# A change to a kernel

A Trainium2 kernel in raw Bass. Each change is traced through the code before it is run; then its result is given, and at the end why.

## The inputs

From the reference program:

~~~python
kernel_name = 'mk_macaron_d1_jaxref_r4_484ca6'
~~~

The reference program's inputs, by name, type and shape:

~~~text
L0_attn_x: float32 [32, 512, 256]
L0_attn_Wq: float32 [256, 256]
L0_attn_Wk: float32 [256, 256]
L0_attn_Wv: float32 [256, 256]
L0_attn_Wf: float32 [256, 256]
L0_attn_g_norm_w: float32 [64]
L0_attn_Wo: float32 [256, 256]
L0_ffn_m1: float32 [256, 64]
L0_ffn_m2: float32 [64, 16, 64]
L0_ffn_mb: float32 [16, 64]
L0_ffn_w1: float32 [256, 16, 64]
L0_ffn_w2: float32 [64, 16, 256]
L0_ffn_b2: float32 [256]
~~~

## The kernel

This version passes the check below. Parts that the changes do not touch are left out, as marked.

~~~python
from contextlib import ExitStack
import concourse.bass as bass
from concourse import mybir
P = 128
class Tile:
    def __init__(self, n0, base, tiles, i=None, unroll=2):
        self.n = n0 if i is None else i * unroll + n0
        self.row = self.n - base
        self.slot = n0 % 2
# ... lines 10 to 15 stand in the diff
        return not isinstance(self.n, int) or 0 <= self.n - lag < self.last
def after(eng, sem, tile, lag=0):
    if tile.has(lag):
        eng.wait_ge(sem, tile.n + (1 - lag))
def after_dma(eng, sems, tile, lag=0):
    if tile.has(lag):
# ... lines 22 to 28 stand in the diff
    high = max(o for _, o, _ in stages)
    def step(s, i=None):
        for stage, offset, extra in stages:
            if i is not None or 0 <= s + offset < tiles + extra:
                stage(Tile(base + s + offset, base, tiles, i, unroll))
    start = -(-(longest_lag - low) // unroll) * unroll
    trips = max((tiles - high - start) // unroll, 0)
    for s in range(-high, start):
        step(s)
    if trips:
        with eng.Fori(0, trips) as i:
            for s in range(unroll):
                step(start + s, i)
    for s in range(start + trips * unroll, tiles - low):
        step(s)
def build(nc, a, out, tiles, d_model, d_ff, d2, d_low, heads):
    f32, f16, bf16 = mybir.dt.float32, mybir.dt.float16, mybir.dt.bfloat16
# ... lines 46 to 48 left out
    KD = d_model // P
    KF = d_ff // P
    GROUPS = d_ff // d2
    BANK = 512
    EPS = 1e-5
    S_LOW = 64.0
    S_UP = 64.0
    S_DOWN = 16.0
    FFN_SCALE = 0.5 / (S_UP * S_DOWN)
# ... lines 58 to 60 left out
    HD = d_model // heads
    PAIRS = d_model // P
    CHUNKS = 4
    GATE = 1.0 / 8.0
    QK_SCALE = float(HD) ** -0.5
    MIDDLE = P // 2
    ctx = ExitStack()
    with ctx:
        def sb(name, shape, dt=f32):
            return ctx.enter_context(nc.sbuf_tensor(name, shape, dt))
        def sem(name):
            return ctx.enter_context(nc.semaphore(name))
        def pair(name):
            return [sem(f"{name}0"), sem(f"{name}1")]
        def four(name):
            return [sem(f"{name}{r}") for r in range(4)]
        def psum(scope, name, cols, dt=f32):
            return scope.enter_context(nc.psum_tensor(name, [P, cols], dt))
        ident16 = sb("ident16", [P, P], f16)
        far_ident = sb("far_ident", [P, P], bf16)
        w1_hl = sb("w1_hl", [P, 2, KD, d_ff], f16)
# ... lines 82 to 91 left out
        wqkfv_hl = sb("wqkfv_hl", [P, 2, KD, 4 * d_model], f16)
# ... lines 93 to 104 left out
        loaded = {n: sem(f"loaded_{n}") for n in names + ["b2", "wqkfv", "wo", "g"]}
        mb_rows_placed = sem("mb_rows_placed")
        ident_zeroed, ident_made = sem("ident_zeroed"), sem("ident_made")
        far_zeroed = sem("far_zeroed")
        consts_set = sem("consts_set")
        highs_made, lows_made = sem("highs_made"), sem("lows_made")
        mb_chain = sem("mb_chain")
        masks_zeroed, masks_made, wo_scaled = sem("masks_zeroed"), sem("masks_made"), sem("wo_scaled")
        with ExitStack() as staging:
            def st(name, shape, dt=f32):
                return staging.enter_context(nc.sbuf_tensor(name, shape, dt))
# ... lines 116 to 128 left out
            with nc.Block() as block:
                @block.sync
                def _(sp):
# ... lines 132 to 138 left out
                    sp.dma_start(mb_f[:, :], a["mb"].rearrange("(a x) y -> a (x y)", a=1)).then_inc(loaded["mb"], 16)
# ... lines 140 to 203 left out
                def _(act):
                    nc.scalar.preload_act_table_set("natural_log_exp_and_others")
                    act.wait_ge(loaded["m1"], 32)
                    nc.scalar.activation(m1_hl[:, 0], m1_f[:, :, :], ACT.Copy, scale=S_LOW).then_inc(highs_made, 1)
                    act.wait_ge(loaded["m2"], 32)
                    nc.scalar.activation(m2_high2[:, :], m2_f[:, :], ACT.Copy, scale=S_LOW).then_inc(highs_made, 1)
                    act.wait_ge(loaded["w1"], 16)
                    nc.scalar.activation(w1_hl[:, 0], w1_f[:, :, :], ACT.Copy, scale=S_UP).then_inc(highs_made, 1)
                    act.wait_ge(loaded["w2"], 32)
                    nc.scalar.activation(w2_hl[:, 0], w2_f[:, :, :], ACT.Copy, scale=S_DOWN).then_inc(highs_made, 1)
                    act.wait_ge(loaded["b2"], 16)
                    nc.scalar.activation(half_b2[:, :], b2_f[:, :], ACT.Copy, scale=0.5).then_inc(highs_made, 1)
                    act.wait_ge(loaded["wqkfv"], 64)
                    nc.scalar.activation(wqkfv_hl[:, 0], wqkfv_f[:, :, :, :].rearrange("p k n d -> p k (n d)"),
                                         ACT.Copy, scale=S_ATT).then_inc(highs_made, 1)
                    act.wait_ge(wo_scaled, 1)
                    nc.scalar.activation(wo_hl[:, 0], wo_f[:, :, :], ACT.Copy, scale=S_ATT).then_inc(highs_made, 1)
# ... lines 221 to 259 left out
        class Norm:
            def __init__(self, tag, x):
# ... lines 262 to 267 left out
                self.xn_hl = sb(f"{tag}_xn_hl", [P, 2, 2, d_model], f16)
                self.xT_hl = sb(f"{tag}_xT_hl", [P, 4, 2, KD, P], f16)
                self.loaded = pair(f"{tag}_x_loaded")
                self.stats_made, self.moments_made = sem(f"{tag}_stats_made"), sem(f"{tag}_moments_made")
# ... lines 272 to 278 stand in the diff
            def stats(self, dve, t, made=None):
                after(dve, self.centred, t, lag=2)
                after(dve, self.var_eps_made, t, lag=2)
                if made is None:
                    after_dma(dve, self.loaded, t)
                else:
                    after(dve, made, t)
                nc.vector.bn_stats(self.stats_sb[:, t.slot], self.x[:, t.slot]).then_inc(self.stats_made, 1)
# ... lines 287 to 290 left out
            def centre(self, pool, t):
# ... lines 292 to 297 left out
                                        ALU.pow).then_inc(self.rstd_made, 1)
                nc.gpsimd.tensor_tensor(self.xc[:, t.slot], self.x[:, t.slot],
                                        self.moments[:, t.slot, 0:1].broadcast_to([P, d_model]), ALU.subtract
                                        ).then_inc(self.centred, 1)
# ... lines 302 to 308 stand in the diff
                after(dve, self.high_made, t)
# ... lines 310 to 327 stand in the diff
                for lp, rp in ((0, 0), (0, 1), (1, 0)):
                    last = nc.tensor.matmul(dst, left(lp, k), right(rp, k), start=(k == 0 and lp == rp),
                                            stop=(k == blocks - 1 and lp == 1))
            return last
        def ffn_phase(src, dst, base, projected=None):
            src_t = src.rearrange("(t p) d -> t p d", p=P)
# ... lines 334 to 355 stand in the diff
                qkvf_stored = pair("qkvf_stored")
            low_hl = fb("low_hl", [P, 2, P], f16)
            runmax = fb("runmax", [P, d_ff])
            unpicked = fb("unpicked", [P, 2, d_ff], bf16)
            midT_hl = fb("midT_hl", [P, 2, 2, KF, P], f16)
            with nc.Block() as block:
                @block.sync
                def _(sp):
                    def load_residual(t):
                        after(sp, out_made, t, lag=2)
                        sp.dma_start(x_res[:, t.slot], src_t[t.row]).then_inc(res_loaded[t.slot], 16)
                    def store(t):
                        after(sp, out_made, t)
# ... lines 369 to 374 stand in the diff
                        stages += [(store_projected, -6)]
                    pipeline(sp, stages, tiles, base, UNROLL, LONGEST_LAG)
                    if projected is not None:
                        for s in range(2):
                            sp.wait_ge(qkvf_stored[s], 16 * tiles // 2)
                    for s in range(2):
                        sp.wait_ge(out_stored[s], 16 * (base + tiles) // 2)
                @block.gpsimd
                def _(pool):
# ... lines 384 to 387 left out
                    stages = [(add_bias, -1), (lambda t: norm.centre(pool, t), 5)]
                    if projected is not None:
                        stages += [(lambda t: norm2.centre(pool, t), -2)]
                    pipeline(pool, stages, tiles, base, UNROLL, LONGEST_LAG)
                @block.scalar
                def _(act):
# ... lines 394 to 400 stand in the diff
                        after(act, logits_done, t, lag=2)
# ... lines 402 to 429 stand in the diff
                    groups = runmax[:, :].rearrange("p (g d) -> p g d", g=GROUPS)
                    def first_max(t):
                        after(dve, logits_done, t)
                        nc.vector.tensor_tensor_scan(runmax[:, :], restart[:, :], logits_ps[:, :], FLOOR,
                                                     ALU.add, ALU.max).then_inc(runmax_made, 1)
                    def reached(t):
# ... lines 436 to 439 left out
                    def reject(t):
                        after(dve, step_made, t)
                        after(dve, mid_picked, t, lag=2)
                        nc.vector.tensor_tensor(
                            unpicked[:, t.slot].rearrange("p (g d) -> p g d", g=GROUPS),
                            step[:, :, 0:d2], step[:, :, 1:d2 + 1],
# ... lines 446 to 452 stand in the diff
                        after(dve, low_high_made, t)
                        nc.vector.tensor_tensor(low_hl[d_low:P, t.slot], low_ps[d_low:P, :],
                                                low_hl[d_low:P, t.slot], ALU.subtract).then_inc(low_low_made, 1)
                    def finish(t):
                        after(dve, res_done, t)
                        after(dve, res_biased, t)
                        after_dma(dve, out_stored, t, lag=2)
# ... lines 460 to 476 stand in the diff
                    def mask_logits(t):
                        after(pe, low_low_made, t)
                        after(pe, low_h1_made, t)
                        after(pe, runmax_made, t, lag=1)
                        for c in range(2):
                            cols = slice(c * BANK, (c + 1) * BANK)
                            nc.tensor.matmul(logits_ps[:, cols], low_hl[:, t.slot], m2_high2[:, cols],
                                             start=True, stop=False)
                            last = nc.tensor.matmul(logits_ps[:, cols], low_h1[:, t.slot], m2_low_mb[:, cols],
# ... lines 486 to 497 stand in the diff
                    def pick(t):
# ... lines 499 to 547 stand in the diff
            dst_t = dst.rearrange("(t p) d -> t p d", p=P)
            base, UNROLL, LONGEST_LAG = 0, 4, 6
            D = d_model
# ... lines 551 to 564 stand in the diff
            qkv = fb("qkv", [P, 4, 3, D])
            gate = fb("gate", [P, 4, D])
            absgate = fb("absgate", [P, 2, D])
# ... lines 568 to 575 left out
            decay_col = fb("decay_col", [P, 4, PAIRS])
            St = fb("St", [P, 4, D])
            kT_StT = fb("kT_StT", [P, 4, 2, PAIRS, P])
            PtT = fb("PtT", [P, 2, PAIRS, P])
            masked = fb("masked", [P, 2, 2, 2, PAIRS * P])
            logit = fb("logit", [P, 2, D])
# ... lines 582 to 588 left out
            o_raw = fb("o_raw", [P, 2, D])
# ... lines 590 to 598 left out
            S = {n: sem(n) for n in (
# ... lines 600 to 608 left out
            def heads_of(ap):
                return ap.rearrange("p (h m) -> p h m", h=heads)
            def pairs_of(ap):
                return ap.rearrange("p (a c) -> p a c", a=PAIRS)
# ... lines 613 to 616 left out
            def after_chunk(eng, sem, t, counted, lag=0):
                chunk = (t.chunk - lag) % CHUNKS
                if chunk in counted and t.has(lag):
                    seq = t.seq + (t.chunk - lag) // CHUNKS
                    eng.wait_ge(sem, seq * len(counted) + chunk - counted[0] + 1)
            def after_last_chunk(eng, sem, t, counted, lag):
                if (t.chunk - lag) % CHUNKS not in counted:
                    lag += 1
                after_chunk(eng, sem, t, counted, lag)
            with nc.Block() as block:
                @block.sync
                def _(sp):
                    def load_gate(t):
                        after(sp, S["gate_logsig"], t, lag=4)
                        sp.dma_start(gate[:, t.ring], projected[t.row, :, 3]).then_inc(gate_loaded[t.ring], 16)
                    def load_qkv(t):
                        after(sp, S["o_done"], t, lag=4)
                        sp.dma_start(qkv[:, t.ring], projected[t.row, :, 0:3]).then_inc(qkv_loaded[t.ring], 16)
                    def load_residual(t):
                        after(sp, S["att_res_added"], t, lag=2)
                        sp.dma_start(x_res[:, t.slot], src_t[t.row]).then_inc(res_loaded[t.slot], 16)
                    def store(t):
                        after(sp, S["att_res_added"], t)
                        sp.dma_start(dst_t[t.row], x_out[:, t.slot]).then_inc(out_stored[t.slot], 16)
                    pipeline(sp, [(load_residual, -3), (load_qkv, 2), (load_gate, 6), (store, -4)],
                             tiles, base, UNROLL, LONGEST_LAG)
                    for s in range(2):
                        sp.wait_ge(out_stored[s], 16 * tiles // 2)
# ... lines 645 to 679 left out
                def _(act):
                    nc.scalar.preload_act_table_set("natural_log_exp_and_others")
                    def gate_abs(t):
                        after_ring_dma(act, gate_loaded, t)
                        nc.scalar.activation(absgate[:, t.slot], gate[:, t.ring], ACT.Abs
                                             ).then_inc(S["gate_abs"], 1)
                    def gate_softplus(t):
# ... lines 687 to 702 left out
                    def exp_sums(t):
# ... lines 704 to 708 left out
                        nc.scalar.activation(expG[:, t.ring], G_ps, ACT.Exp).then_inc(S["expG_made"], 1)
                        if t.chunk:
                            after_chunk(act, S["decay_own_made"], t, LATER, lag=4)
                            nc.scalar.activation(decay_rows[:, t.ring], decay_ps, ACT.Exp
# ... lines 713 to 719 stand in the diff
                        after(act, S["B_done"], t, lag=4)
                        nc.scalar.activation(kT_StT[:, t.ring],
                                             bank_T[:, :].rearrange("p (n a t) -> p n a t", n=2, a=PAIRS),
                                             ACT.Copy).then_inc(S["T_made"], 1)
                    def softmax_exp(t):
# ... lines 725 to 727 left out
                        for h in range(heads):
                            cols = slice(h * HD, (h + 1) * HD)
                            last = nc.scalar.activation(prob[:, t.slot, cols], logit[:, t.slot, cols], ACT.Exp,
                                                        bias=minus_top[:, t.slot, h:h + 1],
                                                        accum_out=total[:, t.slot, h:h + 1])
                        last.then_inc(S["prob_made"], 1)
                    def evacuate_PtT(t):
                        after(act, S["PtT_done"], t)
                        after(act, S["o_done"], t, lag=2)
                        nc.scalar.activation(PtT[:, t.slot], pairs_of(PtT_ps), ACT.Copy).then_inc(S["PtT_made"], 1)
                    def square(t):
# ... lines 739 to 742 left out
                    def o_high(t):
                        after(act, S["o_norm_made"], t)
                        after(act, S["oT_done"], t, lag=2)
                        nc.scalar.activation(o_hl[:, t.slot, 0], o_norm[:, t.slot], ACT.Copy
                                             ).then_inc(S["o_high_made"], 1)
                    def evacuate_oT(t):
# ... lines 749 to 756 stand in the diff
                def _(dve):
                    def gate_logsig(t):
                        after(dve, S["gate_ln"], t)
                        after(dve, S["gate_low"], t, lag=2)
                        after(dve, S["keep_made"], t, lag=2)
                        nc.vector.scalar_tensor_tensor(logsig[:, t.slot], gate[:, t.ring], 0.0, lnone[:, t.slot],
                                                       ALU.min, ALU.subtract).then_inc(S["gate_logsig"], 1)
# ... lines 764 to 770 left out
                    def mask_AB(t):
                        has_A, has_B = t.has(0), t.has(2)
                        which = slice(0 if has_A else 1, 2 if has_B else 1)
# ... lines 774 to 778 left out
                        nc.vector.tensor_tensor(
                            masked[:, t.slot, :, which].rearrange("p z b (a t) -> p z (b a) t", a=PAIRS),
                            pair_ps[:, :, which].rearrange("p z b (a t) -> p z (b a) t", a=PAIRS),
                            causal[:, :].rearrange("p (z b t) -> p z b t", z=1, b=1
                                                   ).broadcast_to([P, 2, count * PAIRS, P]),
                            ALU.mult).then_inc(S["AB_masked"], 1)
                    def scale_logits(t):
# ... lines 786 to 792 stand in the diff
                        nc.vector.tensor_reduce(minus_top[:, t.slot], heads_of(logit[:, t.slot]), AX.X, ALU.max,
                                                negate=True).then_inc(S["minus_top_made"], 1)
                    def invert_totals(t):
# ... lines 796 to 798 left out
                    def add_states(t):
# ... lines 800 to 810 left out
                    def decay_Hk(t):
                        if t.chunk:
# ... lines 813 to 815 left out
                            nc.vector.tensor_tensor(state[:, t.slot, 0], state_sum[:, 0],
                                                    pairs_of(decay_own[:, t.ring]), ALU.mult
                                                    ).then_inc(S["Hk_made"], 1)
                    def decay_Hv(t):
                        if t.chunk:
# ... lines 821 to 823 left out
                            for a in range(PAIRS):
                                last = nc.vector.scalar_tensor_tensor(
                                    state[:, t.slot, 1, a], state_sum[:, 1, a], decay_col[:, t.ring, a:a + 1],
                                    own_head[:, :], ALU.mult, ALU.mult)
                            last.then_inc(S["Hv_made"], 1)
                    def divide_o(t):
# ... lines 830 to 836 stand in the diff
                        after(dve, S["o_sq_made"], t)
                        nc.vector.tensor_reduce(o_sum[:, t.slot], heads_of(o_sq[:, t.slot]), AX.X, ALU.add
                                                ).then_inc(S["o_sum_made"], 1)
                    def o_low(t):
# ... lines 841 to 843 left out
                    def finish(t):
                        after(dve, S["proj_done"], t)
                        after_dma(dve, res_loaded, t)
                        after_dma(dve, out_stored, t, lag=2)
                        nc.vector.scalar_tensor_tensor(x_out[:, t.slot], out_ps, HD ** 0.5 / S_ATT,
# ... lines 849 to 855 stand in the diff
                def _(pe):
                    def transpose_kSt(t):
                        after_ring_dma(pe, qkv_loaded, t)
                        after(pe, S["St_made"], t)
                        after(pe, S["T_made"], t, lag=1)
                        for n, rows in enumerate((qkv[:, t.ring, 1], St[:, t.ring])):
                            for a in range(PAIRS):
                                at = (n * PAIRS + a) * P
                                last = nc.tensor.transpose(bank_T[:, at:at + P], rows[:, a * P:(a + 1) * P],
                                                           ident32[:, :])
                        last.then_inc(S["T_done"], 1)
                    def head_products(which, left, right, done):
                        for z in range(2):
                            rows = slice(z * HD, (z + 1) * HD)
                            for a in range(PAIRS):
                                last = nc.tensor.matmul(pair_ps[:, z, which, a * P:(a + 1) * P],
                                                        left(rows, a), right(rows, a), start=True, stop=True)
                        last.then_inc(done, 1)
                    def products_A(t):
# ... lines 875 to 877 left out
                        head_products(0, lambda r, a: kT_StT[r, t.ring, 0, a], lambda r, a: qT[r, a], S["A_done"])
                    def products_B(t):
                        after(pe, S["PtT_made"], t)
# ... lines 881 to 908 stand in the diff
                            after_last_chunk(pe, S["state_sum_made"], t, EARLIER, lag=1)
                            k, v = qkv[:, t.ring, 1], qkv[:, t.ring, 2]
                            for n, (left, right) in enumerate(((k, St[:, t.ring]), (St[:, t.ring], v))):
                                for a in range(PAIRS):
                                    cols = slice(a * P, (a + 1) * P)
                                    at = (n * PAIRS + a) * P
                                    last = nc.tensor.matmul(bank_state[:, at:at + P], left[:, cols], right[:, cols],
                                                            start=True, stop=True)
                            last.then_inc(S["update_done"], 1)
                    def log_gate_sums(t):
# ... lines 919 to 923 left out
                        for part in range(2):
                            last = nc.tensor.matmul(G_ps, ramp16[:, :], now[:, part],
                                                    start=(part == 0), stop=(part == 1))
                        if t.chunk:
                            terms = [(late16, past), (early16, now)]
                            for n, (ones, gates) in enumerate(terms):
                                for part in range(2):
                                    last = nc.tensor.matmul(decay_ps, ones[:, :], gates[:, part],
# ... lines 932 to 943 stand in the diff
                            last.then_inc(S["decay_col_done"], 1)
# ... lines 945 to 951 stand in the diff
                                last = nc.tensor.transpose(oT_ps[:, at:at + P], o_hl[:, t.slot, part, k * P:(k + 1) * P],
                                                           ident16[:, :])
                        last.then_inc(S["oT_done"], 1)
                    def project_out(t):
# ... lines 956 to 958 left out
                        three(out_ps, lambda p, k: oT[:, t.slot, p, k], lambda p, k: wo_hl[:, p, k],
                              KD).then_inc(S["proj_done"], 1)
                    def transpose_Pt(t):
                        after(pe, S["Pt_made"], t)
                        after(pe, S["att_res_added"], t, lag=4)
                        for a in range(PAIRS):
# ... lines 965 to 972 stand in the diff
        norm = Norm("ffn", x_in)
        norm2 = Norm("att", x_out)
        res_loaded, out_stored = pair("res_loaded"), pair("out_stored")
        low_done, low_high_made = sem("low_done"), sem("low_high_made")
        low_h1_made, low_low_made = sem("low_h1_made"), sem("low_low_made")
        logits_done, runmax_made, step_made = sem("logits_done"), sem("runmax_made"), sem("step_made")
        unpicked_made, mid_picked = sem("unpicked_made"), sem("mid_picked")
        mid_high_made, mid_low_made = sem("mid_high_made"), sem("mid_low_made")
        res_done, res_biased, out_made = sem("res_done"), sem("res_biased"), sem("out_made")
        x1 = nc.dram_tensor("x1", [tiles * P, d_model], f32, kind="Internal").ap()
        x2 = nc.dram_tensor("x2", [tiles * P, d_model], f32, kind="Internal").ap()
        projected = nc.dram_tensor("projected", [tiles, P, 4, d_model], f32, kind="Internal").ap()
# ... lines 985 to 992 left out
def kernel(**inputs):
# ... lines 994 to 1006 left out
    tokens, d_model = arrays["in_L0_attn_x"].shape
# ... lines 1008 to 1013 left out
~~~

## The check

Each version is built for the chip and then run in the instruction-level simulator with its race detector on. The run must end, and the outputs must be finite and agree with the reference within bounds. A version can fail by a data race, a semaphore race, a deadlock, NaN or inf, wrong values, a read of memory that it has not written, or a refusal by the build. The simulator fills memory that was never written with NaN and refuses most reads of bytes that still belong to an earlier tile. The race detector takes semaphore waits and drains, with what follows from them, as order. Queue order serves between TensorE's matmuls and transposes, except in the row-tile case below; on another engine it does not order a compute instruction's write after an earlier compute instruction's read, whatever the distance. It also counts as data races, when nothing orders them, two engines on one PSUM bank and 32-partition quadrant, reads included; two matmuls from different row tiles of one tiling mode into one bank and quadrant; and two Pool instructions in which different Q7 cores both read or both write the same 16 partitions, the cores being counted from each operand's start partition. A wait on an engine's compute instruction covers its earlier compute instructions. Most reads of SBUF or PSUM bytes last written under another tensor's name are refused, padding included.

## Change 1, to the kernel above

~~~diff
--- before.py
+++ after.py
@@ -10,6 +10,7 @@
         self.half = n0 // 2 if i is None else i * (unroll // 2) + n0 // 2
         self.ring = n0 % 4
         self.chunk = (n0 - base) % 4
+        self.quarter = n0 // 4 if i is None else i * (unroll // 4) + n0 // 4
         self.seq = (n0 - base) // 4 if i is None else i * (unroll // 4) + (n0 - base) // 4
         self.last = base + tiles
     def has(self, lag):
@@ -22,7 +23,8 @@
         eng.wait_ge(sems[tile.slot], tile.half * 16 + 16 * (1 - lag // 2))
 def after_ring_dma(eng, sems, tile, lag=0):
     if tile.has(lag):
-        eng.wait_ge(sems[tile.ring], tile.seq * 16 + 16 * (1 - lag // 4))
+        back, ring = divmod(tile.ring - lag, 4)
+        eng.wait_ge(sems[ring], tile.quarter * 16 + 16 * (1 + back))
 def pipeline(eng, stages, tiles, base, unroll, longest_lag):
     stages = [(*entry, 0)[:3] for entry in stages]
     low = min(o for _, o, _ in stages)
@@ -272,7 +274,7 @@
                 self.var_eps_made, self.rstd_made = sem(f"{tag}_var_eps_made"), sem(f"{tag}_rstd_made")
                 self.centred = sem(f"{tag}_centred")
                 self.high_made, self.low_made = sem(f"{tag}_xn_high_made"), sem(f"{tag}_xn_low_made")
-                self.xT_done, self.xT_made = sem(f"{tag}_xT_done"), sem(f"{tag}_xT_made")
+                self.xT_turned = four(f"{tag}_xT_turned")
             def load(self, sp, t, src_t):
                 after(sp, self.centred, t, lag=2)
                 sp.dma_start(self.x[:, t.slot], src_t[t.row]).then_inc(self.loaded[t.slot], 16)
@@ -302,7 +304,7 @@
             def high(self, act, t):
                 after(act, self.rstd_made, t)
                 after(act, self.centred, t)
-                after(act, self.xT_done, t, lag=2)
+                after_ring_dma(act, self.xT_turned, t, lag=2)
                 nc.scalar.activation(self.xn_hl[:, t.slot, 0], self.xc[:, t.slot], ACT.Copy,
                                      scale=self.rstd[:, t.slot]).then_inc(self.high_made, 1)
             def low(self, dve, t):
@@ -310,18 +312,13 @@
                 nc.vector.scalar_tensor_tensor(self.xn_hl[:, t.slot, 1], self.xc[:, t.slot], self.rstd[:, t.slot],
                                                self.xn_hl[:, t.slot, 0], ALU.mult,
                                                ALU.subtract).then_inc(self.low_made, 1)
-            def transpose(self, pe, t, xT_ps):
-                after(pe, self.low_made, t)
-                after(pe, self.xT_made, t, lag=1)
-                for part in range(2):
-                    for k in range(KD):
-                        at = (part * KD + k) * P
-                        last = nc.tensor.transpose(xT_ps[:, at:at + P],
-                                                   self.xn_hl[:, t.slot, part, k * P:(k + 1) * P], ident16[:, :])
-                last.then_inc(self.xT_done, 1)
-            def evacuate(self, act, t, xT_ps):
-                after(act, self.xT_done, t)
-                nc.scalar.activation(self.xT_hl[:, t.ring], xT_ps, ACT.Copy).then_inc(self.xT_made, 1)
+            def ready_to_turn(self, act, t, read):
+                after(act, self.low_made, t)
+                after(act, read, t, lag=4)
+            def turn(self, act, t):
+                act.dma_start_transpose(self.xT_hl[:, t.ring].rearrange("p n k t -> p (n k) t"),
+                                        self.xn_hl[:, t.slot].rearrange("p n d -> p (n d)")
+                                        ).then_inc(self.xT_turned[t.ring], 16)
         def three(dst, left, right, blocks):
             last = None
             for k in range(blocks):
@@ -334,22 +331,20 @@
             dst_t = dst.rearrange("(t p) d -> t p d", p=P)
             UNROLL, LONGEST_LAG = 8, 4
             D = d_model
-            MIDS = 1 if projected is not None else 2
             scope = ExitStack()
             def fb(name, shape, dt=f32):
                 return scope.enter_context(nc.sbuf_tensor(f"{name}_{base}", shape, dt))
             logits_ps = psum(scope, f"logits_ps_{base}", 2 * BANK)
-            mid_ps = [psum(scope, f"mid_ps{s}_{base}", 2 * BANK) for s in range(MIDS)]
-            front_ps = psum(scope, f"front_ps_{base}", BANK)
-            res_ps = psum(scope, f"res_ps_{base}", BANK)
-            xT_ps = front_ps[:, 0:BANK // 2].bitcast(f16)
-            low_ps = front_ps[:, BANK // 2:BANK // 2 + P]
+            mid_ps = [psum(scope, f"mid_ps{s}_{base}", 2 * BANK) for s in range(2)]
+            res_bank = psum(scope, f"res_bank_{base}", BANK)
+            res_ps = res_bank[:, 0:D]
             PER_BANK = BANK // P
-            x1T_ps = res_ps[:, BANK // 2:BANK].bitcast(f16)
             xT_hl = norm.xT_hl
-            if projected is not None:
-                qk_ps = psum(scope, "qk_ps", BANK)
-                vf_ps = psum(scope, "vf_ps", BANK)
+            if projected is None:
+                low_ps = psum(scope, f"low_ps_{base}", BANK)[:, 0:P]
+            else:
+                low_ps = res_bank[:, D:D + P]
+                qkvf_ps = psum(scope, "qkvf_ps", BANK)
                 qkvf_out = scope.enter_context(nc.sbuf_tensor("qkvf_out", [P, 2, 4, D], f32))
                 qk_projected, vf_projected = sem("qk_projected"), sem("vf_projected")
                 swish_made, vf_scaled = sem("swish_made"), sem("vf_scaled")
@@ -369,6 +364,7 @@
                         sp.dma_start(dst_t[t.row], x_out[:, t.slot]).then_inc(out_stored[t.slot], 16)
                     def store_projected(t):
                         after(sp, vf_scaled, t)
+                        after(sp, swish_made, t)
                         sp.dma_start(projected[t.row], qkvf_out[:, t.slot]).then_inc(qkvf_stored[t.slot], 16)
                     stages = [(lambda t: norm.load(sp, t, src_t), 6), (load_residual, 0), (store, -2)]
                     if projected is not None:
@@ -394,7 +390,7 @@
                     def mid_high(t):
                         after(act, mid_picked, t)
                         after(act, res_done, t, lag=2)
-                        nc.scalar.activation(midT_hl[:, t.slot, 0], mid_ps[t.slot % MIDS][:, :], ACT.Relu
+                        nc.scalar.activation(midT_hl[:, t.slot, 0], mid_ps[t.slot][:, :], ACT.Relu
                                              ).then_inc(mid_high_made, 1)
                     def low_high(t):
                         after(act, low_done, t)
@@ -402,28 +398,25 @@
                         nc.scalar.activation(low_hl[:, t.slot], low_ps, ACT.Copy).then_inc(low_high_made, 1)
                         nc.scalar.activation(low_h1[0:d_low, t.slot], low_ps[0:d_low, :],
                                              ACT.Copy).then_inc(low_h1_made, 1)
-                    def evacuate_xT(t):
-                        after(act, mid_picked, t, lag=4)
-                        norm.evacuate(act, t, xT_ps)
-                    def evacuate_x1T(t):
-                        after(act, vf_projected, t, lag=4)
-                        norm2.evacuate(act, t, x1T_ps)
                     def swish(t):
                         after(act, qk_projected, t)
                         after_dma(act, qkvf_stored, t, lag=2)
-                        nc.scalar.activation(qkvf_out[:, t.slot, 0:2], qk_ps[:, :].rearrange("p (n d) -> p n d", n=2),
+                        nc.scalar.activation(qkvf_out[:, t.slot, 0:2], qkvf_ps[:, :].rearrange("p (n d) -> p n d", n=2),
                                              ACT.Silu, scale=1.0 / S_ATT).then_inc(swish_made, 1)
                     def scale_vf(t):
                         after(act, vf_projected, t)
-                        nc.scalar.activation(qkvf_out[:, t.slot, 2:4], vf_ps[:, :].rearrange("p (n d) -> p n d", n=2),
+                        nc.scalar.activation(qkvf_out[:, t.slot, 2:4], qkvf_ps[:, :].rearrange("p (n d) -> p n d", n=2),
                                              ACT.Copy, scale=1.0 / S_ATT).then_inc(vf_scaled, 1)
                     high = (lambda t: norm.high(act, t), 4)
+                    ready = (lambda t: norm.ready_to_turn(act, t, mid_picked), 3)
+                    turn = (lambda t: norm.turn(act, t), 3)
                     if projected is not None:
                         nc.scalar.preload_act_table_set("silu_and_others")
-                        stages = [high, (lambda t: norm2.high(act, t), -3), (low_high, 2), (mid_high, 0),
-                                  (evacuate_xT, 3), (evacuate_x1T, -4), (swish, -5), (scale_vf, -5)]
+                        stages = [high, (lambda t: norm2.ready_to_turn(act, t, qk_projected), -4),
+                                  (lambda t: norm2.high(act, t), -3), (lambda t: norm2.turn(act, t), -4),
+                                  ready, (mid_high, 0), (scale_vf, -5), (low_high, 2), turn, (swish, -5)]
                     else:
-                        stages = [high, (low_high, 2), (mid_high, 0), (evacuate_xT, 3)]
+                        stages = [high, (low_high, 2), ready, (mid_high, 0), turn]
                     pipeline(act, stages, tiles, base, UNROLL, LONGEST_LAG)
                 @block.vector
                 def _(dve):
@@ -446,7 +439,7 @@
                             ALU.is_ge).then_inc(unpicked_made, 1)
                     def mid_low(t):
                         after(dve, mid_high_made, t)
-                        nc.vector.scalar_tensor_tensor(midT_hl[:, t.slot, 1], mid_ps[t.slot % MIDS][:, :], 0.0,
+                        nc.vector.scalar_tensor_tensor(midT_hl[:, t.slot, 1], mid_ps[t.slot][:, :], 0.0,
                                                        midT_hl[:, t.slot, 0], ALU.max,
                                                        ALU.subtract).then_inc(mid_low_made, 1)
                     def low_low(t):
@@ -460,17 +453,22 @@
                         if projected is not None:
                             after(dve, norm2.centred, t, lag=2)
                         nc.vector.scalar_tensor_tensor(x_out[:, t.slot],
-                                                       res_ps[:, 0:d_model], FFN_SCALE,
+                                                       res_ps, FFN_SCALE,
                                                        x_res[:, t.slot], ALU.mult, ALU.add).then_inc(out_made, 1)
+                    def low_of_x1(t):
+                        after(dve, norm.stats_made, t, lag=-8)
+                        after(dve, norm2.stats_made, t, lag=-1)
+                        norm2.low(dve, t)
                     stages = [(finish, -2), (lambda t: norm.stats(dve, t), 5), (low_low, 2), (first_max, 1),
                               (reached, 1), (lambda t: norm.aggregate(dve, t), 5),
                               (lambda t: norm.low(dve, t), 4), (reject, 1), (mid_low, 0)]
                     if projected is not None:
-                        stages = [(finish, -2), (lambda t: norm.stats(dve, t), 5), (low_low, 2),
-                                  (lambda t: norm2.stats(dve, t, out_made), -2), (first_max, 1), (reached, 1),
+                        stages = [(finish, -2), (lambda t: norm.stats(dve, t), 5),
+                                  (lambda t: norm2.stats(dve, t, out_made), -2),
+                                  (low_of_x1, -3),
                                   (lambda t: norm.aggregate(dve, t), 5), (lambda t: norm2.aggregate(dve, t), -2),
-                                  (lambda t: norm2.low(dve, t), -3), (lambda t: norm.low(dve, t), 4),
-                                  (reject, 1), (mid_low, 0)]
+                                  (lambda t: norm.low(dve, t), 4), (mid_low, 0), (low_low, 2), (first_max, 1),
+                                  (reached, 1), (reject, 1)]
                     pipeline(dve, stages, tiles, base, UNROLL, LONGEST_LAG)
                 @block.tensor
                 def _(pe):
@@ -486,12 +484,12 @@
                                                     start=False, stop=True)
                         last.then_inc(logits_done, 1)
                     def up(t):
-                        after(pe, mid_low_made, t, lag=MIDS)
+                        after(pe, mid_low_made, t, lag=2)
                         for c in range(KF):
                             cols = slice(c * P, (c + 1) * P)
                             for k in range(KD):
                                 for wp, xp in ((0, 0), (0, 1), (1, 0)):
-                                    nc.tensor.matmul(mid_ps[t.slot % MIDS][:, cols], w1_hl[:, wp, k, cols],
+                                    nc.tensor.matmul(mid_ps[t.slot][:, cols], w1_hl[:, wp, k, cols],
                                                      xT_hl[:, t.ring, xp, k],
                                                      start=(c % PER_BANK == 0 and k == 0 and wp == xp),
                                                      stop=False, skip_group_check=True)
@@ -499,49 +497,47 @@
                         after(pe, unpicked_made, t)
                         for c in range(KF):
                             cols = slice(c * P, (c + 1) * P)
-                            last = nc.tensor.matmul(mid_ps[t.slot % MIDS][:, cols], unpicked[:, t.slot, cols],
+                            last = nc.tensor.matmul(mid_ps[t.slot][:, cols], unpicked[:, t.slot, cols],
                                                     far_ident[:, :], start=False, stop=True,
                                                     skip_group_check=True)
                         last.then_inc(mid_picked, 1)
                     def low_rank(t):
-                        after(pe, norm.xT_made, t)
+                        after_ring_dma(pe, norm.xT_turned, t)
                         after(pe, low_low_made, t, lag=1)
                         after(pe, low_h1_made, t, lag=1)
+                        if projected is not None:
+                            after(pe, out_made, t, lag=4)
                         three(low_ps, lambda p, k: m1_hl[:, p, k], lambda p, k: xT_hl[:, t.ring, p, k],
                               KD).then_inc(low_done, 1)
                     def down(t):
                         after(pe, mid_low_made, t)
                         after(pe, out_made, t, lag=1)
                         if projected is not None:
-                            after(pe, norm2.xT_made, t, lag=3)
-                        three(res_ps[:, 0:d_model],
+                            after(pe, low_h1_made, t, lag=-3)
+                            after(pe, low_low_made, t, lag=-3)
+                        three(res_ps,
                               lambda p, k: midT_hl[:, t.slot, p, k], lambda p, k: w2_hl[:, p, k],
                               KF).then_inc(res_done, 1)
-                    def transpose_x(t):
-                        after(pe, low_h1_made, t, lag=1)
-                        after(pe, low_low_made, t, lag=1)
-                        norm.transpose(pe, t, xT_ps)
-                    def transpose_x1(t):
-                        after(pe, out_made, t, lag=-2)
-                        norm2.transpose(pe, t, x1T_ps)
                     def project_qk(t):
-                        after(pe, norm2.xT_made, t)
-                        after(pe, swish_made, t, lag=1)
+                        after(pe, vf_scaled, t)
                         x1T = norm2.xT_hl
                         for a in range(PAIRS):
                             cols = slice(a * P, (a + 1) * P)
-                            three(qk_ps[:, cols], lambda p, k: wqkfv_hl[:, p, k, cols],
+                            three(qkvf_ps[:, cols], lambda p, k: wqkfv_hl[:, p, k, cols],
                                   lambda p, k: x1T[:, t.ring, p, k], KD)
-                        three(qk_ps[:, D:2 * D], lambda p, k: x1T[:, t.ring, p, k],
+                        three(qkvf_ps[:, D:2 * D], lambda p, k: x1T[:, t.ring, p, k],
                               lambda p, k: wqkfv_hl[:, p, k, D:2 * D], KD).then_inc(qk_projected, 1)
                     def project_vf(t):
-                        after(pe, vf_scaled, t, lag=1)
-                        three(vf_ps[:, :], lambda p, k: norm2.xT_hl[:, t.ring, p, k],
+                        after_ring_dma(pe, norm2.xT_turned, t)
+                        after(pe, swish_made, t, lag=1)
+                        three(qkvf_ps[:, :], lambda p, k: norm2.xT_hl[:, t.ring, p, k],
                               lambda p, k: wqkfv_hl[:, p, k, 2 * D:4 * D], KD).then_inc(vf_projected, 1)
-                    stages = [(mask_logits, 1), (low_rank, 2), (up, 0), (pick, 0), (transpose_x, 3)]
                     if projected is not None:
-                        stages += [(transpose_x1, -4), (project_qk, -5), (project_vf, -5)]
-                    pipeline(pe, stages + [(down, -1)], tiles, base, UNROLL, LONGEST_LAG)
+                        stages = [(up, 0), (pick, 0), (project_vf, -5), (low_rank, 2), (mask_logits, 1),
+                                  (project_qk, -5), (down, -1)]
+                    else:
+                        stages = [(mask_logits, 1), (low_rank, 2), (up, 0), (pick, 0), (down, -1)]
+                    pipeline(pe, stages, tiles, base, UNROLL, LONGEST_LAG)
             scope.close()
         def attention_phase(src, projected, dst):
             src_t = src.rearrange("(t p) d -> t p d", p=P)
@@ -551,14 +547,15 @@
             scope = ExitStack()
             def fb(name, shape, dt=f32):
                 return scope.enter_context(nc.sbuf_tensor(name, shape, dt))
-            bank_rows = psum(scope, "bank_rows", BANK)
+            bank_logits = psum(scope, "bank_logits", BANK)
             bank_pair = psum(scope, "bank_pair", 2 * BANK)
             bank_T = psum(scope, "bank_T", BANK)
             bank_state = psum(scope, "bank_state", BANK)
             bank_G = psum(scope, "bank_G", BANK)
-            bank_16 = psum(scope, "bank_16", BANK)
+            bank_o = psum(scope, "bank_o", BANK)
             bank_ends = psum(scope, "bank_ends", BANK)
-            oT_ps = bank_16[:, 0:BANK].bitcast(f16)[:, 0:2 * D]
+            L_ps, col_ps = bank_logits[:, 0:D], bank_logits[:, D:D + PAIRS]
+            o_ps, oT_ps = bank_o[:, 0:D], bank_o[:, D:2 * D].bitcast(f16)
             out_ps, PtT_ps = bank_ends[:, 0:D], bank_ends[:, D:2 * D]
             G_ps, decay_ps = bank_G[:, 0:D], bank_G[:, D:2 * D]
             pair_ps = bank_pair[:, :].rearrange("p (z b c) -> p z b c", z=2, b=2)
@@ -713,7 +710,7 @@
                                                  ).then_inc(S["decay_rows_made"], 1)
                             after_chunk(act, S["decay_col_done"], t, LATER)
                             after_chunk(act, S["Hv_made"], t, LATER, lag=4)
-                            nc.scalar.activation(decay_col[:, t.ring], bank_16[:, 0:PAIRS], ACT.Exp
+                            nc.scalar.activation(decay_col[:, t.ring], col_ps, ACT.Exp
                                                  ).then_inc(S["decay_col_made"], 1)
                     def evacuate_T(t):
                         after(act, S["T_done"], t)
@@ -749,8 +746,8 @@
                         after(act, S["oT_done"], t)
                         after(act, S["proj_done"], t, lag=2)
                         nc.scalar.activation(oT[:, t.slot], oT_ps, ACT.Copy).then_inc(S["oT_made"], 1)
-                    pipeline(act, [(gate_abs, 4), (evacuate_PtT, -1), (square, -2), (gate_softplus, 4),
-                                   (evacuate_T, 1), (softmax_exp, 0), (o_high, -2), (evacuate_oT, -3),
+                    pipeline(act, [(evacuate_PtT, -1), (evacuate_T, 1), (square, -2), (gate_abs, 4),
+                                   (gate_softplus, 4), (softmax_exp, 0), (o_high, -2), (evacuate_oT, -3),
                                    (gate_high, 4), (exp_sums, 2)],
                              tiles, base, UNROLL, LONGEST_LAG)
                 @block.vector
@@ -786,7 +783,7 @@
                         after(dve, S["L_done"], t)
                         after(dve, S["expG_made"], t)
                         after(dve, S["prob_made"], t, lag=2)
-                        nc.vector.scalar_tensor_tensor(logit[:, t.slot], bank_rows[:, 0:D], QK_SCALE,
+                        nc.vector.scalar_tensor_tensor(logit[:, t.slot], L_ps, QK_SCALE,
                                                        expG[:, t.ring], ALU.mult, ALU.mult
                                                        ).then_inc(S["logit_made"], 1)
                         after(dve, S["logit_made"], t)
@@ -830,7 +827,7 @@
                         after(dve, S["o_done"], t)
                         after(dve, S["inv_total_made"], t)
                         after(dve, S["o_norm_made"], t, lag=2)
-                        nc.vector.tensor_tensor(heads_of(o_raw[:, t.slot]), heads_of(bank_rows[:, 0:D]),
+                        nc.vector.tensor_tensor(heads_of(o_raw[:, t.slot]), heads_of(o_ps),
                                                 per_head(inv_total[:, t.slot]), ALU.mult
                                                 ).then_inc(S["o_raw_made"], 1)
                     def sum_squares(t):
@@ -849,7 +846,7 @@
                                                        x_res[:, t.slot], ALU.mult, ALU.add
                                                        ).then_inc(S["att_res_added"], 1)
                     pipeline(dve, [(divide_o, -2), (decay_Hv, 0), (sum_squares, -2), (scale_logits, 0),
-                                   (gate_logsig, 4), (add_states, 0), (decay_Hk, 1), (mask_AB, 1, 2), (o_low, -2),
+                                   (gate_logsig, 4), (mask_AB, 1, 2), (add_states, 0), (decay_Hk, 1), (o_low, -2),
                                    (invert_totals, 0), (finish, -4), (make_St, 2)],
                              tiles, base, UNROLL, LONGEST_LAG)
                 @block.tensor
@@ -881,28 +878,30 @@
                         pe.wait_ge(S["AB_masked"], t.n + 2)
                         head_products(1, lambda r, a: kT_StT[r, t.ring, 1, a], lambda r, a: PtT[r, t.slot, a],
                                       S["B_done"])
-                    def with_state(t, left, which, made, inner, right, done):
+                    def with_state(t, dst, left, which, made, inner, right, done):
                         after_chunk(pe, made, t, LATER)
                         for a in range(PAIRS):
                             if t.chunk:
-                                nc.tensor.matmul(bank_rows[:, a * P:(a + 1) * P], left[:, a],
+                                nc.tensor.matmul(dst[:, a * P:(a + 1) * P], left[:, a],
                                                  state[:, t.slot, which, a], start=True, stop=True)
                             for z in range(2):
                                 at = a * P + z * HD
-                                last = nc.tensor.matmul(bank_rows[:, at:at + HD], inner[:, z, a * P:(a + 1) * P],
+                                last = nc.tensor.matmul(dst[:, at:at + HD], inner[:, z, a * P:(a + 1) * P],
                                                         right[:, at:at + HD], start=(t.chunk == 0),
                                                         stop=True,
                                                         skip_group_check=True)
                         last.then_inc(done, 1)
                     def logits(t):
                         after(pe, S["AB_masked"], t)
-                        after(pe, S["o_raw_made"], t, lag=2)
-                        with_state(t, pairs_of(qkv[:, t.ring, 0]), 0, S["Hk_made"], masked[:, t.slot, :, 0],
+                        after_last_chunk(pe, S["decay_col_made"], t, LATER, lag=-1)
+                        after(pe, S["logit_made"], t, lag=1)
+                        with_state(t, L_ps, pairs_of(qkv[:, t.ring, 0]), 0, S["Hk_made"], masked[:, t.slot, :, 0],
                                    St[:, t.ring], S["L_done"])
                     def read_out(t):
                         pe.wait_ge(S["AB_masked"], t.n + 3)
-                        after(pe, S["logit_made"], t, lag=-1)
-                        with_state(t, PtT[:, t.slot], 1, S["Hv_made"], masked[:, t.slot, :, 1],
+                        after(pe, S["o_raw_made"], t, lag=1)
+                        after(pe, S["oT_made"], t, lag=2)
+                        with_state(t, o_ps, PtT[:, t.slot], 1, S["Hv_made"], masked[:, t.slot, :, 1],
                                    qkv[:, t.ring, 2], S["o_done"])
                     def update_states(t):
                         if t.chunk < CHUNKS - 1:
@@ -932,12 +931,12 @@
                                                             start=(n == 0 and part == 0), stop=(n == 1 and part == 1))
                         last.then_inc(S["G_done"], 1)
                         if t.chunk:
-                            after(pe, S["oT_made"], t, lag=5)
+                            after(pe, S["logit_made"], t, lag=2)
                             after_last_chunk(pe, S["decay_col_made"], t, LATER, lag=1)
                             for a in range(PAIRS):
                                 for n, (ones, gates) in enumerate(terms):
                                     for part in range(2):
-                                        last = nc.tensor.matmul(bank_16[:, a:a + 1],
+                                        last = nc.tensor.matmul(col_ps[:, a:a + 1],
                                                                 gates[:, part, a * P:(a + 1) * P], ones[:, 0:1],
                                                                 start=(n == 0 and part == 0),
                                                                 stop=(n == 1 and part == 1))
@@ -945,7 +944,7 @@
                     def transpose_o(t):
                         after(pe, S["o_low_made"], t)
                         after(pe, S["oT_made"], t, lag=1)
-                        after_last_chunk(pe, S["decay_col_made"], t, LATER, lag=-4)
+                        after(pe, S["o_raw_made"], t, lag=-1)
                         for part in range(2):
                             for k in range(KD):
                                 at = (part * KD + k) * P
@@ -965,8 +964,8 @@
                             last = nc.tensor.transpose(PtT_ps[:, a * P:(a + 1) * P], Pt[:, t.slot, a * P:(a + 1) * P],
                                                        ident32[:, :])
                         last.then_inc(S["PtT_done"], 1)
-                    pipeline(pe, [(logits, 0), (transpose_kSt, 1), (transpose_o, -3), (update_states, 0),
-                                  (products_A, 1), (products_B, -1), (log_gate_sums, 2), (project_out, -4),
+                    pipeline(pe, [(transpose_kSt, 1), (logits, 0), (transpose_o, -3), (products_A, 1),
+                                  (products_B, -1), (update_states, 0), (log_gate_sums, 2), (project_out, -4),
                                   (read_out, -1), (transpose_Pt, 0)],
                              tiles, base, UNROLL, LONGEST_LAG)
             scope.close()
~~~

### Trace

1. The hunks, in order.
   - `Tile` gains `quarter`. `after_ring_dma` picks a ring and a count by `divmod`.
   - `Norm`: `xT_done`/`xT_made` become `xT_turned`, four DMA semaphores. `transpose`/`evacuate` become `ready_to_turn`/`turn`, a DMA transpose on the ACT queue from `xn_hl` into `xT_hl`.
   - FFN PSUM: `mid_ps` always has two buffers, `front_ps` goes, `low_ps` moves into `res_bank` (projected) or its own bank, and `qk_ps`/`vf_ps` merge into `qkvf_ps`.
   - SP `store_projected` also waits for `swish_made`.
   - ACT: the evacuations go; the stage order puts `scale_vf` before `swish`.
   - DVE: `low_of_x1` adds waits, and stages are reordered.
   - PE: new waits in `low_rank`, `down`, `project_qk` and `project_vf`; stages are reordered.
   - Attention: PSUM banks are reassigned (`bank_logits` holds L and `col_ps`, `bank_o` holds o and oT), with new waits and stage orders.

2. Is the ring count right? For n=6, lag 2: ring 2, `divmod(0,4)=(0,0)`, quarter 1, so the wait is for ring 0 at 16+16=32, the second turn there (tile 4). For n=5, lag 2: `divmod(-1,4)=(-1,3)`, wait ring 3 at 16, which is tile 3. In the loop, unroll 8 gives `i*2 + n0//4`. For base 0, `quarter` equals `seq`, so the gate and qkv loads keep their counts. The arithmetic holds.

3. PSUM totals, in banks. Projected: logits 2, mid 4, `res_bank` 1, `qkvf_ps` 1, which is 8. Not projected: 2+4+1+1 = 8. Attention: 1+2+1+1+1+1+1 = 8. All fit.

4. Do the DMA transposes race?
   - `turn(t)` follows `after(act, self.low_made, t)`, and `low` waits for `high_made`, so both halves of `xn_hl[slot]` are written.
   - The overwrite by `high(t+2)` waits for `xT_turned` at lag 2, and `low(t+2)` waits for that `high`.
   - `xT_hl[ring]` is rewritten after `mid_picked(t-4)`; PE issues `low_rank` and `up` of that tile before its `pick`.
   - For norm2 the wait is `qk_projected(t-4)`, after `project_vf` in PE order.
   - The Trainium skill's DMA page calls transposes from different streams corrupting. Here both norms issue from ACT, which is one stream. The data is 2-byte, SBUF to SBUF, from an HWDGE engine.

   No fault here.

5. Shared `res_bank`, projected phase. At PE step s, `low_rank(s+2)` waits for `out_made(s-2)`; the last `down` issued was s-2, so DVE has finished reading. `down(s-1)` waits for `low_h1_made` and `low_low_made` at lag -3, which is tile s+2, so ACT and DVE have left the bank. Near the end `has` drops waits for tiles that do not exist. The bank conflict closes.

6. `qkvf_ps`: `project_vf(t)` waits for `swish_made(t-1)`, the last reader of the qk contents; `project_qk(t)` waits for `vf_scaled(t)`. PSUM is ordered.

7. FFN deadlock? At step s, PE runs `up(s)`, `pick(s)` (reject(s) was the end of DVE step s-1), `project_vf(s-5)` (turned in ACT step s-1; swish(s-6) in ACT step s-1), `low_rank(s+2)`, `mask_logits(s+1)`, `project_qk(s-5)`. ACT reaches `scale_vf(s-5)` after `mid_high(s)`, which needs only `pick(s)`. `low_of_x1(s-3)` waits for `stats(s+5)` and norm2 `stats(s-2)`, both issued earlier in the same DVE step. Loop steps stay below `tiles - high`, so those tiles exist. No cycle appears.

8. SBUF side of the merged projection: who guards `qkvf_out[:, t.slot]`, which has two slots? Its writers are `swish` (`0:2`) and `scale_vf` (`2:4`), both on ACT; its reader is the DMA `sp.dma_start(projected[t.row], qkvf_out[:, t.slot])`, which increments `qkvf_stored[t.slot]`. A writer at tile t must wait for the store of t-2.
   - `swish` has `after_dma(act, qkvf_stored, t, lag=2)`.
   - `scale_vf` has only `after(act, vf_projected, t)`.
   - Before the change the stages were `(swish, -5), (scale_vf, -5)`, so the wait in `swish(t)` stood ahead of `scale_vf(t)` on ACT and covered it.
   - Now the order is `(scale_vf, -5), (low_high, 2), turn, (swish, -5)`. `scale_vf(t)` runs first, and PE demands it: `project_qk(t)` waits for `vf_scaled(t)`, and `swish(t)` waits for `qk_projected(t)`. The wait always comes after the write.

9. Does another path close it? Take t=2, slot 0. Store of tile 0 reads `qkvf_out[:, 0]` after `vf_scaled` ≥ 1 and `swish_made` ≥ 1. `scale_vf(2)` waits for `vf_projected` ≥ 3. That matmul waits for `swish_made` ≥ 2, which is `swish(1)`; for `swish(1)` the lag-2 tile is -1, so it waits for no store. For a middle tile t=10, `swish(9)` waited for the store of tile 7, in slot 1. Store 8, in slot 0, is waited on first by `swish(10)`, after the write.
   - The other printed waits on `qkvf_stored` are SP's at the end of the phase.
   - The new `after(sp, swish_made, t)` orders the store after its producers, not the next writer after the store.
   - Would a later SP DMA help? The skill's DMA page says completion is not FIFO per issuing engine. Also, SP issues store t-2 at its step t+4, last in that step; DMAs issued after it begin with the load of t+11, while DVE at step t+5 needs the load of t+10. No such load stands in front of `scale_vf(t)`.

   So ACT's write of `qkvf_out[:, slot, 2:4]` at tile t and the DMA's read at t-2 are unordered, from t=2 on.

10. The attention banks, briefly. `logits(t)` waits for `decay_col_made` of t+1 (or of t when chunk is 3) and `logit_made(t-1)`. The `col_ps` matmuls for tile s+2 wait for `logit_made(s)`. `read_out(t)` waits for `o_raw_made(t-1)` and `oT_made(t-2)`; `transpose_o(t)` waits for `o_raw_made(t+1)`. At step s all of these name work issued in step s-1 or earlier in step s. No second fault appears. The attention lines left out are not relied on.

11. Weighing. The DMA transposes, the shared banks and the wait order close. The moved `scale_vf` write has lost the `qkvf_stored` wait that used to precede it, and nothing printed replaces it. The first FFN phase meets this at its third tile, on every schedule, since the detector goes by order and not by elapsed time. The forecast is a data race on `qkvf_out` between the ACT write and the SP store. A build refusal of the transpose's operands is the lesser risk.

Verdict before the run: it fails with a data race (chance of passing: 6 in 100).

### Result

The version failed with a data race.

~~~text
RaceCondition: Single-core race (core 0)
WRITE(qkvf_out) without proper synchronization with prior op READ(qkvf_out) that updates qkvf_stored0 to 16, but this WRITE only waited on qkvf_stored0 >= 0. The prior op is SDMA packets on HWDGE queue of SP (qSPDynamicHW) engines 0,1,2,3,4,5,6,7,8,9,10,11,12,13,14,15 (#42 on engine 0).
Prior Instruction I-224 :  SP DMACopy wait:S[swish_made]>=1 out=[dt.float32@projected_set:[[1024, 128], [1, 1024]]] in=[dt.float32@qkvf_out_set:[[2048, 128], [1, 1024]]] queue=qSPDynamicHW mode=Copy oob_is_err=True cce_op=AluOpType.bypass single_packet=False ant_dge_precooked=True  update:S[qkvf_stored0]+=16
Current Instruction I-1186 : ACT Activation wait:S[vf_projected]>=3 out=[dt.float32@qkvf_out_set+512:[[2048, 128], [1, 512]]] in=[dt.float32@qkvf_ps_set:[[512, 128], [1, 512]], 0, 0.015625, 0] func=ActivationFunctionType.Copy  update:S[vf_scaled]++1
~~~

## Trying a fix

Steps 8 and 9 found this. I-1186 is `scale_vf(2)` (vf_projected>=3, offset 512); I-224 is the tile 0 store, raising qkvf_stored0 to 16. The repair must supply the lag-2 store wait before `scale_vf` writes; the one in `swish` comes too late.

~~~diff
--- before.py
+++ after.py
@@ -405,4 +405,5 @@
                                              ACT.Silu, scale=1.0 / S_ATT).then_inc(swish_made, 1)
                     def scale_vf(t):
+                        after_dma(act, qkvf_stored, t, lag=2)
                         after(act, vf_projected, t)
                         nc.scalar.activation(qkvf_out[:, t.slot, 2:4], qkvf_ps[:, :].rearrange("p (n d) -> p n d", n=2),
~~~

For tile 2 the added wait asks qkvf_stored0 for 16, before ACT's first write to that slot; `swish` follows it. The next increment comes from the store of tile 2, which waits for `vf_scaled`, so the count is unambiguous. SP issues the store of t-2 one step earlier, from finished work, so no deadlock is expected. The remaining risk is a fault that the early stop hid, in later FFN tiles or in the rearranged attention banks with their left-out lines. Chance of passing: 82 in 100.

The patched version passed the check.

The run confirms that the added wait ends the race and that the simulator meets no deadlock or later fault; the patched version was not run on a chip. The patch cures the fault. Its order is needed: `scale_vf(t)` can no longer overlap the store of t-2. The wait left in `swish` repeats the same count and could be dropped. The change's other hunks were not tested alone, so none is proven by itself.

## Why change 1 failed

The deciding rule is the check's: a DMA read and a later engine write of the same bytes need a semaphore wait or a drain, or what follows from them, that orders the write after the read. Before the change, `(swish, -5), (scale_vf, -5)` let `swish`'s wait stand ahead of `scale_vf` on ACT.

A chip could be harmed (not run): the Trainium skill's architecture page has engines parallel unless a semaphore joins them, and its DMA page gives only the full count of 16 as proof that a DMA has ended. A store still reading when `scale_vf(2)` writes could send tile 2's values in the `2:4` part to tile 0's row.

The trace in hindsight. The trace's forecast was right, by the right cause. Steps 8 and 9 decided it. Step 7 is false in "`mid_high(s)`, which needs only `pick(s)`": it also has `after(act, res_done, t, lag=2)`, that is `res_done(s-2)`; `down(s-2)` stands in PE step s-1, so no cycle follows. Step 10 says the left-out attention lines are not relied on, yet its "or of t when chunk is 3" needs `LATER`, whose definition is left out. The patched version settles step 11's doubt about the transpose's operands, for the build, and the absence of deadlock, for the simulator.

To carry over. When stages on one engine are reordered, list each wait that an earlier stage made on behalf of a later one over the same buffer slot, here the wait for the store that frees `qkvf_out`, and check that it still precedes the first write to that slot, or that another chain of waits orders that write.
